# A change to a kernel

A Trainium2 kernel in raw Bass. Each change is traced through the code before it is run; then its result is given, and at the end why.

## The inputs

From the reference program:

~~~python
kernel_name = 'mk_decoder_preln_d2_seqx_r8_85d0f6'
~~~

The reference program's inputs, by name, type and shape:

~~~text
x: float32 [4, 256, 256]
ctx_512: float32 [4, 256, 64]
mask_SxS2_bk1: bool [256, 256]
mask_BxS2_bf0: bool [4, 256]
L0_attn_Wq: float32 [3, 256, 256]
L0_attn_Wk: float32 [3, 256, 256]
L0_attn_Wv: float32 [3, 256, 256]
L0_attn_fc_w: float32 [256, 256]
L0_attn_fc_b: float32 [256]
L0_xattn_W_k: float32 [64, 64]
L0_xattn_b_k: float32 [64]
L0_xattn_ln_gamma: float32 [256]
L0_xattn_ln_beta: float32 [256]
L0_ffn_W_up: float32 [16, 448, 256]
L0_ffn_W_gate: float32 [16, 448, 256]
L0_ffn_W_down: float32 [16, 256, 448]
L0_ffn_gate_inp: float32 [16, 256]
L1_attn_Wq: float32 [256, 256]
L1_attn_Wk: float32 [256, 256]
L1_attn_Wv: float32 [256, 256]
L1_attn_Wb: float32 [256, 16]
L1_attn_bb: float32 [16]
L1_attn_Wo: float32 [256, 256]
L1_xattn_Wq: float32 [64, 64]
L1_xattn_bq: float32 [64]
L1_xattn_Wk: float32 [64, 64]
L1_xattn_bk: float32 [64]
L1_ffn_gate_w: float32 [256, 64]
L1_ffn_gate_proj: float32 [64, 256, 96]
L1_ffn_up_proj: float32 [64, 256, 96]
L1_ffn_down_proj: float32 [64, 96, 256]
~~~

## The kernel

This version passes the check below. Parts that the changes do not touch are left out, as marked.

~~~python
from contextlib import ExitStack
import numpy as np
import concourse.bass as bass
from concourse import mybir
F32 = mybir.dt.float32
F32R = mybir.dt.float32r
BF16 = mybir.dt.bfloat16
F16 = mybir.dt.float16
I32 = mybir.dt.int32
U8 = mybir.dt.uint8
ALU = mybir.AluOpType
ACT = mybir.ActivationFunctionType
AX = mybir.AxisListType
P = 128
B, S, C = 4, 256, 256
TOKENS = B * S
TILES = TOKENS // P
TPB = S // P
KC = C // P
DC = 64
AH = 3
# ... lines 22 to 32 left out
def stage_semaphore(nc, k, name):
    semaphore = k.stage.enter_context(nc.semaphore(name))
# ... lines 35 to 46 left out
    def link(instruction):
        count[0] += 1
        instruction.then_inc(semaphore, 1)
        engine.wait_ge(semaphore, count[0])
# ... lines 51 to 55 left out
        link(dve.scalar_tensor_tensor(out=t, in0=out, scalar=-0.5, in1=out, op0=ALU.mult, op1=ALU.mult))
        link(dve.tensor_tensor(t, t, v, ALU.mult))
        link(dve.scalar_tensor_tensor(out=out, in0=t, scalar=1.5, in1=out, op0=ALU.add, op1=ALU.mult))
def split_matmul(pe, out, stationary, moving, start, stop):
    for n, (a, b) in enumerate(PASSES):
        last = pe.matmul(out, stationary[a], moving[b], start=start and n == 0, stop=stop and n == 2,
                         skip_group_check=True)
    return last
def prologue(nc, k, io, norm):
    ctx = k.ctx
    sb = lambda name, shape, dt: ctx.enter_context(nc.sbuf_tensor(name, shape, dt))
    sem = lambda name: stage_semaphore(nc, k, name)
    with ExitStack() as own:
        tmp = lambda name, shape, dt: own.enter_context(nc.sbuf_tensor(name, shape, dt))
        ctx_t = tmp("ctx_t", [DC + 1, TOKENS], F32)
# ... lines 71 to 79 stand in the diff
        fct = tmp("fct", [P, KC, C], F32)
# ... lines 81 to 89 stand in the diff
            def _(sp):
                sp.dma_start(ctx_t[0:DC, :], io["ctx_t"]).then_inc(loaded_ctx, 16)
                sp.dma_start(k.x[:], io["x"].rearrange("b (t p) c -> p (b t) c", p=P)).then_inc(x_in, 16)
                for tile, w, bias in ((wkv, io["x0_wt"], io["x0_b"]), (wqx, io["x1_wqt"], io["x1_bq"]), (wkx, io["x1_wkt"], io["x1_bk"])):
                    sp.dma_start(tile[0:DC, :], w).then_inc(loaded_ctx, 16)
                    sp.dma_start(tile[DC:DC + 1, :], bias.rearrange("(a n) -> a n", a=1)).then_inc(loaded_ctx, 16)
# ... lines 96 to 104 stand in the diff
                pool.wait_ge(ident_set, 1)
                pool.affine_select(out=k.ident[:], in_=k.ident[:], compare_op=ALU.not_equal, fill=1.0, base=0,
                                   pattern=[[-1, P]], channel_multiplier=1).then_inc(ident_set, 1)
            @block.tensor
            def _(pe):
                pe.wait_ge(loaded_ctx, 16 * 7)
                pe.wait_ge(ones_set, 1)
                for n, (kind, i) in enumerate(jobs):
                    bank = k.ps[:, n % 8, :]
                    if n >= 8:
                        pe.wait_ge(high_out, n - 7)
# ... lines 116 to 119 left out
                    if kind in (KVT, QX, KX):
                        w = {KVT: wkv, QX: wqx, KX: wkx}[kind]
                        last = pe.matmul(bank[0:DC, :], w[:], ctx_t[:, i * 512:(i + 1) * 512], start=True, stop=True)
                    elif kind == KV:
# ... lines 124 to 135 stand in the diff
                                left = (wq if kind == M_ else wv)[:, i, d, e * P:(e + 1) * P]
                                right = wk[:, i, d, :] if kind == M_ else fct[:, d, :]
                                last = pe.matmul(bank[:, e * C:(e + 1) * C], left, right, start=d == 0, stop=d == KC - 1)
                    last.then_inc(product, 1)
                pe.wait_ge(high_out, len(jobs))
# ... lines 141 to 144 left out
            def _(act):
                for n, (kind, i) in enumerate(jobs):
                    bank = k.ps[:, n % 8, :]
                    act.wait_ge(product, n + 1)
                    if kind in (KVT, QX, KX):
                        out = {KVT: k.kv_t, QX: q_x, KX: k_x}[kind]
# ... lines 151 to 159 stand in the diff
                    else:
                        act.activation(k.g_[0][:, i, :, :].rearrange("p a c -> p (a c)"), bank, ACT.Copy)\
                           .then_inc(high_out, 1)
                norm.split_high(act)
            @block.vector
            def _(dve):
                dve.memset(k.one[:], 1.0)
                dve.memset(ctx_t[DC:DC + 1, :], 1.0).then_inc(ones_set, 1)
                dve.wait_ge(x_in, 16)
                norm.normalise(dve)
                for n in splits:
                    kind, i = jobs[n]
                    dve.wait_ge(high_out, n + 1)
                    half = k.m_ if kind == M_ else k.g_
                    dve.scalar_tensor_tensor(
# ... lines 175 to 177 left out
                        op0=ALU.mult, op1=ALU.subtract).then_inc(low_out, 1)
                norm.split_low(dve)
def norm_tensors(nc, k, scope):
    k.norms += 1
    k.xn = scope.enter_context(nc.sbuf_tensor(f"xn_{k.norms}", [P, TILES, C], F32))
    k.xt = [scope.enter_context(nc.sbuf_tensor(f"xt{s}_{k.norms}", [P, KC, TOKENS], F32R)) for s in range(2)]
class LayerNorm:
    def __init__(self, nc, k, name):
        sem = lambda what: stage_semaphore(nc, k, f"{name}_{what}")
        self.k = k
        self.stats, self.step, self.normed = sem("stats"), sem("step"), sem("normed")
        self.turned, self.high_out, self.low_out = sem("turned"), sem("high"), sem("low")
    def normalise(self, dve):
        k, stats, normed = self.k, self.stats, self.normed
        st, mv, rstd, t = k.ln_stats, k.ln_mv, k.ln_rstd, k.ln_t
        link = make_link(dve, self.step)
# ... lines 194 to 201 left out
        for i in range(TILES):
            dve.tensor_scalar(k.xn[:, i, :], k.x[:, i, :], mv[:, i, 0:1], rstd[:, i:i + 1],
                              ALU.subtract, ALU.mult).then_inc(normed, 1)
    def split_low(self, dve):
        k, high_out, low_out = self.k, self.high_out, self.low_out
        for i in range(TILES):
            dve.wait_ge(high_out, i + 1)
            dve.tensor_tensor(k.xt[1][:, :, i * P:(i + 1) * P],
                              k.ps[:, i % 4, 0:KC * P].rearrange("p (a c) -> p a c", a=KC),
                              k.xt[0][:, :, i * P:(i + 1) * P].bitcast(F32), ALU.subtract).then_inc(low_out, 1)
# ... lines 212 to 220 left out
    def split_high(self, act):
        k, turned, high_out = self.k, self.turned, self.high_out
# ... lines 223 to 229 left out
        sem = lambda what: stage_semaphore(nc, k, f"{name}_{what}")
# ... lines 231 to 283 left out
def attention0(nc, k, io):
    sem = lambda what: stage_semaphore(nc, k, f"a0_{what}")
    with ExitStack() as own:
        tmp = lambda name, shape, dt: own.enter_context(nc.sbuf_tensor(name, shape, dt))
# ... lines 288 to 303 left out
        with nc.Block() as block:
# ... lines 305 to 314 left out
            def _(pe):
# ... lines 316 to 339 left out
                for n, (b, h) in enumerate(its):
                    if n >= 2:
                        pe.wait_ge(exped, n - 1)
                    for m in range(TPB):
                        for c in range(KC):
                            tok = b * S + m * P
# ... lines 346 to 352 left out
                    for m in range(TPB):
                        for c in range(KC):
                            tok = b * S + m * P
# ... lines 356 to 365 left out
            def _(act):
# ... lines 367 to 370 left out
                for n, (b, h) in enumerate(its):
# ... lines 372 to 382 left out
                    act.activation(e[0][:, n % 2, :, :], e32[:, n % 2, :, :], ACT.Copy).then_inc(e_high, 1)
            @block.vector
            def _(dve):
# ... lines 386 to 391 left out
                def add(b):
                    dve.wait_ge(summed, AH * (b + 1))
# ... lines 394 to 405 left out
                for n, (b, h) in enumerate(its):
# ... lines 407 to 418 left out
                    dve.tensor_tensor(v[1][:, n % 2, :, :], v32[:, n % 2, :, :], v[0][:, n % 2, :, :].bitcast(F32),
                                      ALU.subtract).then_inc(v_done, 1)
                    dve.wait_ge(e_high, n + 1)
                    dve.tensor_tensor(e[1][:, n % 2, :, :], e32[:, n % 2, :, :], e[0][:, n % 2, :, :].bitcast(F32),
                                      ALU.subtract).then_inc(e_low, 1)
# ... lines 424 to 426 left out
def cross0(nc, k, io, weights):
    sem = lambda what: stage_semaphore(nc, k, f"x0_{what}")
    with ExitStack() as own:
        tmp = lambda name, shape, dt: own.enter_context(nc.sbuf_tensor(name, shape, dt))
# ... lines 431 to 436 stand in the diff
        den = tmp("x0_den", [P, TILES], F32)
        rden = tmp("x0_rden", [P, TILES], F32)
# ... lines 439 to 445 stand in the diff
            def _(sp):
# ... lines 447 to 452 stand in the diff
            @block.tensor
            def _(pe):
                for b in range(B):
                    pe.wait_ge(whole, b + 1)
                    for c in range(KC):
                        last = pe.matmul(k.ps[0:DC, b, 0:S], k.kv[:, b * TPB + c, :], p32[:, c, b * S:(b + 1) * S],
                                         start=c == 0, stop=c == KC - 1)
                    last.then_inc(mid_product, 1)
                for b in range(B):
                    pe.wait_ge(mid_out, b + 1)
                    for t in range(TPB):
                        tok = b * S + t * P
# ... lines 465 to 476 stand in the diff
                                   accum_out=den[:, t:t + 1]).then_inc(exped, 1)
            @block.vector
            def _(dve):
                link = make_link(dve, step)
                for b in range(B):
                    tok = slice(b * S, (b + 1) * S)
                    dve.tensor_tensor(p32[:, :, tok], k.xt[0][:, :, tok].bitcast(F32), k.xt[1][:, :, tok].bitcast(F32),
# ... lines 484 to 496 left out
                for t in range(TILES):
                    dve.scalar_tensor_tensor(out=sim[:, t, :], in0=k.ps[:, 4 + t // TPB, (t % TPB) * S:(t % TPB + 1) * S],
                                             scalar=k.ln_mv[:, t, 0:1], in1=gamma[:], op0=ALU.subtract, op1=ALU.mult)\
                        .then_inc(scaled, 1)
                for t in range(TILES):
                    dve.wait_ge(scaled, t + 1)
# ... lines 503 to 513 left out
        last = dve.max(r.top8[:, t, :], logits[:, t, 0:width])
# ... lines 515 to 522 left out
        last = dve.match_replace(chosen[:, t, :], r.top8[:, t, :], logits[:, t, :], -r.least)
# ... lines 524 to 535 left out
PAIRS = E0 // 2
HALF = TOKENS // 2
def split_gate(pool, weights, experts):
    pool.wait_ge(weights.gate_in, 16)
    pool.tensor_tensor(weights.gate_s[0][:], weights.gate_w[:], weights.k.one[:].rearrange("p (a c) -> p a c", a=1)
                       .broadcast_to([P, KC, experts]), ALU.mult).then_inc(weights.gate_split, 1)
# ... lines 542 to 546 left out
        sem = lambda what: stage_semaphore(nc, k, f"e0_{what}")
        tmp = lambda name, shape, dt: own.enter_context(nc.sbuf_tensor(f"e0_{name}", shape, dt))
# ... lines 549 to 578 left out
def experts0(nc, k, io, weights):
    sem = lambda what: stage_semaphore(nc, k, f"e0_{what}")
    with ExitStack() as own:
        tmp = lambda name, shape, dt: own.enter_context(nc.sbuf_tensor(f"e0_{name}", shape, dt))
# ... lines 583 to 597 left out
        with nc.Block() as block:
# ... lines 599 to 618 left out
            def _(pe):
                pe.sem_inc(down_product, 16)
                with pe.Fori(0, PAIRS // 2) as i:
                    for j in range(2):
# ... lines 623 to 637 left out
                        for half in range(2):
                            pe.wait_ge(h_done, 28 * i + 14 * j + HP * (half + 1) + 2)
                            for t in range(TILES // 2):
                                pe.wait_ge(added, 16 * i + 8 * j + 4 * half + t + 1)
                                tok = slice(t * P, (t + 1) * P)
# ... lines 643 to 703 left out
HN, HD = 16, 16
BLOCK = 32
SLOT = 64
# ... lines 707 to 709 left out
LQ, LK, RK = range(3)
KK, QK = range(2)
def attention1(nc, k, io):
    sem = lambda what: stage_semaphore(nc, k, f"a1_{what}")
    with ExitStack() as own:
        tmp = lambda name, shape, dt: own.enter_context(nc.sbuf_tensor(f"a1_{name}", shape, dt))
# ... lines 716 to 730 left out
        e_turned, et_out, s_ready, s_turn, s_out = (sem("e_turned"), sem("et_out"), sem("s_ready"), sem("s_turn"),
# ... lines 732 to 735 left out
        r_product, r_ready, u_product, u_out = sem("r_product"), sem("r_ready"), sem("u_product"), sem("u_out")
# ... lines 737 to 739 left out
        diag_out, scaled, u_zeroed = sem("diag_out"), sem("scaled"), sem("u_zeroed")
# ... lines 741 to 745 left out
        with ExitStack() as first:
# ... lines 747 to 763 left out
            def prepare(pool):
# ... lines 765 to 780 left out
                pool.tensor_tensor(w[0][:], w32[:], k.one[:].rearrange("p (a c) -> p a c", a=1)
                                   .broadcast_to([P, KC, NW + VB]), ALU.mult).then_inc(w_split, 1)
                pool.wait_ge(w_split, 1)
                pool.tensor_tensor(w[1][:], w32[:], w[0][:].bitcast(F32), ALU.subtract).then_inc(w_split, 1)
            layernorm(nc, k, "ln3", fetch, prepare)
            with nc.Block() as block:
# ... lines 787 to 806 left out
                def _(act):
                    for t in range(TILES):
# ... lines 809 to 811 left out
                        act.activation(beta[:, t, :], k.ps[:, 2 * (t % 2) + 1, HN * HD:VB], ACT.Copy).then_inc(v_out, 1)
# ... lines 813 to 832 left out
        srow = tmp("srow", [P, B, HN, TPB], F32)
        s_turned = tmp("s_turned", [HN * TPB, P], F32)
        s_blk = tmp("s_blk", [P, BLOCK], F32)
        e = tmp("e", [P, 2, 2, E1COLS], F32)
        dg = tmp("dg", [P, HN, TPB, BLOCK], F32)
        blk_pad = tmp("blk", [P, BLOCK + 1, BLOCK], F32)
        blk = blk_pad[:, 0:BLOCK, :]
        prod = tmp("prod", [P, BLOCK * BLOCK], F32)
        u = tmp("u", [P, TPB, HN // 2, 4 * HD], F32)
        u_of = lambda t, h: u[:, t, h // 2, 3 * HD * (h % 2):3 * HD * (h % 2) + HD]
        u_padded = lambda t, h: u[:, t, h // 2, 2 * HD * (h % 2):2 * HD * (h % 2) + 2 * HD]
        rhs = tmp("rhs", [P, HN, HD], F32)
        ot = tmp("ot", [P, KC, S], F32)
# ... lines 846 to 851 stand in the diff
        STEPS = [("D", r, r + 1) for r in range(1, HB)]
        STEPS += [("W", 0, 3), ("W", 3, 6), ("W", 6, 9), ("W", 9, 13), ("W", 13, 16)]
        STEPS += [("Y", 0, 6), ("Y", 6, 10), ("Y", 10, 13), ("Y", 13, 16)]
# ... lines 855 to 857 left out
        SOLVE = {n: n - 6 for n in range(6, 14)}
        ATTEND = {0: range(0, 3), 1: range(3, 6), 2: range(6, 9), 3: range(9, 12), 4: range(12, 16)}
        INVERT_DEN, TURN_DEN, OUT_DEN, WEIGH_O, PROJECT, ADD = 0, 1, 2, 5, 6, 7
        with nc.Block() as block:
            @block.gpsimd
            def _(pool):
                pool.memset(slots[:, :, :, 3 * HD:SLOT], 0.0).then_inc(pads, 1)
                pool.memset(u[:], 0.0).then_inc(u_zeroed, 1)
                def slots_low(b, t, type_):
                    pool.wait_ge(slot_high, 3 * (TPB * b + t) + type_ + 1)
                    at = 1 if type_ == RK else 2
                    pool.tensor_tensor(slots[:, type_, :, at * HD:(at + 1) * HD], qk[:, TPB * b + t, min(type_, 1), :, :],
                                       slots[:, type_, :, 0:HD], ALU.subtract).then_inc(slot_done, 1)
                def diagonal(b, n):
# ... lines 872 to 875 left out
                    for q in range(P // BLOCK):
                        for t in range(TPB):
                            col = (2 * P if t else 0) + BLOCK * q
                            rows = slice(BLOCK * q, BLOCK * (q + 1))
                            pool.tensor_copy(dg[rows, head:head + 2, t, :], e[rows, at % 2, :, col:col + BLOCK])\
                                .then_inc(diag_out, 1)
                for b in range(B):
# ... lines 883 to 891 left out
                    pool.tensor_tensor(blk, blk, s_blk[:].rearrange("p (r o) -> p r o", o=1).broadcast_to([P, BLOCK, BLOCK]),
                                       ALU.mult).then_inc(scaled, 1)
# ... lines 894 to 897 left out
            def _(sp):
                for b in range(B):
                    sp.wait_ge(diag_out, 8 * (HN // 2) * (b + 1))
                    for t in range(TPB):
                        for q in range(P // BLOCK):
                            sp.dma_start(de[b, :, t, q, :, :].rearrange("h r c -> r h c"),
                                         dg[BLOCK * q:BLOCK * (q + 1), :, t, :]).then_inc(de_out, 16)
# ... lines 905 to 912 left out
                    sp.dma_start(s_blk[:], ds[b].rearrange("a (q r) -> (a q) r", q=P // BLOCK)).then_inc(s_in, 16)
                    sp.wait_ge(inverted, b + 1)
                    sp.dma_start(dy[b].rearrange("h t q c r -> (h t q) (c r)"),
# ... lines 916 to 922 stand in the diff
                                         dy[b, :, t, q, :, :].rearrange("h c r -> c h r")).then_inc(xt_in[b % 2], 16)
            @block.tensor
            def _(pe):
                def turn_slots(b, f):
                    t, type_, part = f // 6, f // 2 % 3, f % 2
                    if f < 2:
                        if b >= 1:
                            pe.wait_ge(et_out, 2 * PAIRS1 * b)
# ... lines 931 to 933 left out
                    for g in range(4):
                        last = pe.transpose(k.ps[:, 4 + f % 2, g * P:(g + 1) * P],
                                            slots[:, type_, :, :].rearrange("p h s -> p (h s)")
                                            [:, (4 * part + g) * P:(4 * part + g + 1) * P], k.ident[:])
                    last.then_inc(a_turned, 1)
                def scores(b, n):
# ... lines 940 to 944 left out
                    left = lt[LK if kind == KK else LQ]
                    for i in range(2):
                        g, rows = (head + i) // 2, slice(SLOT * i, SLOT * i + 3 * HD)
                        bank = k.ps[:, 2 * (at % 2) + i, :]
                        pe.matmul(bank[:, 0:P], left[rows, g, 0:P], lt[RK][rows, g, 0:P], start=True, stop=False,
                                  skip_group_check=True)
                        pe.matmul(bank[:, P:E1COLS], left[rows, g, P:S], lt[RK][rows, g, 0:S], start=False, stop=False,
                                  skip_group_check=True)
                    for i in range(2):
                        bank = k.ps[:, 2 * (at % 2) + i, :]
                        for col in (0, 2 * P):
                            last = pe.matmul(bank[:, col:col + P], identb[:], mask[kind][:], start=False, stop=True,
                                             skip_group_check=True)
                    last.then_inc(scored, 1)
                def turn_e(b, n):
                    at, kind, head = pair_of(b, n)
                    pe.wait_ge(exped, at + 1)
                    for i in range(2):
# ... lines 963 to 965 left out
                        else:
                            pe.wait_ge(et_out, m - 1)
# ... lines 968 to 971 left out
                def turn_s(b):
                    pe.wait_ge(s_ready, b + 1)
                    if b >= 2:
# ... lines 975 to 987 stand in the diff
                        if q > 0:
# ... lines 989 to 1017 stand in the diff
                    a = et[QK][b % 2]
                    for h in heads:
                        rows = slice(2 * HD * (h % 8 // 2), 2 * HD * (h % 8 // 2 + 1))
                        at = S * (h // 8)
                        pe.matmul(k.ps[rows, 7, at:at + S], u_padded(0, h), a[:, h, 0:S], start=h < 8 and h % 2 == 0,
                                  stop=False, skip_group_check=True)
                        last = pe.matmul(k.ps[rows, 7, at + P:at + S], u_padded(1, h), a[:, h, S:S + P], start=False,
                                         stop=True, skip_group_check=True)
                    if heads[-1] == HN - 1:
# ... lines 1027 to 1034 left out
                def project(b):
                    pe.wait_ge(o_ready, b + 1)
                    for t in range(TPB):
                        for c in range(KC):
                            last = pe.matmul(k.ps[:, 7, t * C:(t + 1) * C], ot[:, c, t * P:(t + 1) * P], wo[:, c, :],
                                             start=c == 0, stop=c == KC - 1, skip_group_check=True)
                    last.then_inc(wo_product, 1)
                pe.wait_ge(const_set, 10)
                for it in range(B + 2):
                    front, back, done = it, it - 1, it - 2
# ... lines 1045 to 1047 left out
                    for n in range(PAIRS1):
                        row = SOLVE[n] if 0 <= back < B and n in SOLVE else -1
                        if done >= 0 and n == PROJECT:
                            project(done)
# ... lines 1052 to 1062 stand in the diff
                            turn_den(done)
                        if front < B and n == 10:
                            turn_s(front)
                    if front < B:
                        turn_e(front, PAIRS1 - 1)
            @block.scalar
            def _(act):
                def slots_high(b, t, type_):
# ... lines 1071 to 1073 left out
                    out = slots[:, type_, :, 0:3 * HD].rearrange("p h (a d) -> p h a d", a=3)[:, :, 0:stride + 1:stride, :]
                    act.activation(out.bitcast(F32R), qk[:, TPB * b + t, min(type_, 1), :, :]
                                   .rearrange("p h (a d) -> p h a d", a=1).broadcast_to([P, HN, 2, HD]),
                                   ACT.Copy).then_inc(slot_high, 1)
                def exps(b, n):
                    at, kind, head = pair_of(b, n)
                    act.wait_ge(maxed, 2 * (at + 1))
                    if at >= 2:
                        act.wait_ge(e_turned, 2 * (at - 1))
                        if (at - 2) % PAIRS1 < HN // 2:
                            last_b, last_n = (at - 2) // PAIRS1, (at - 2) % PAIRS1
                            act.wait_ge(diag_out, 8 * (HN // 2 * last_b + last_n + 1))
                    for i in range(2):
                        bank = k.ps[:, 2 * (at % 2) + i, :]
                        for t, cols in ((0, slice(0, P)), (1, slice(P, E1COLS))):
                            last = act.activation(e[:, at % 2, i, cols], bank[:, cols], ACT.Exp,
                                                  bias=nmax[:, kind, head + i, t:t + 1],
                                                  accum_out=den[:, kind, b % 2, head + i, t:t + 1])
                    last.then_inc(exped, 1)
# ... lines 1093 to 1099 stand in the diff
                        act.wait_ge(e_turned, 2 * at + i + 1)
                        act.activation(et[kind][b % 2][:, head + i, :], k.ps[:, 4 + i, 0:E1COLS], ACT.Copy)\
                           .then_inc(et_out, 1)
                def out_slots(b, f):
                    t, type_, part = f // 6, f // 2 % 3, f % 2
                    if b >= 1 and f == 0:
                        act.wait_ge(scored, PAIRS1 * b)
                    act.wait_ge(a_turned, 12 * b + f + 1)
                    act.activation(lt[type_][:, 4 * part:4 * part + 4, t * P:(t + 1) * P],
                                   k.ps[:, 4 + f % 2, :].rearrange("p (g c) -> p g c", g=4), ACT.Copy)\
# ... lines 1110 to 1113 left out
                for it in range(B + 2):
# ... lines 1115 to 1120 left out
                    for n in range(PAIRS1):
                        if done >= 0 and n == OUT_DEN:
                            act.wait_ge(den_turned, done + 1)
                            act.activation(ot[:].rearrange("p c s -> p (c s)"), k.ps[:, 6, :], ACT.Copy).then_inc(den_out, 1)
# ... lines 1125 to 1132 left out
                        if n == 10:
# ... lines 1134 to 1136 left out
                            act.activation(s_turned[:], k.ps[0:HN * TPB, 7, 0:P], ACT.Copy).then_inc(s_out, 1)
# ... lines 1138 to 1140 left out
            def _(dve):
# ... lines 1142 to 1150 left out
                def factors(b):
                    dve.wait_ge(exped, PAIRS1 * b + HN // 2)
# ... lines 1153 to 1162 left out
                def invert(b, steps):
                    for kind, a, z in steps:
                        n = z - a
                        if (kind, a) == ("D", 1):
                            dve.wait_ge(scaled, b + 1)
                            if b >= 1:
                                dve.wait_ge(dy_out, 16 * b)
                        if kind == "D":
                            terms = prod[:, 0:2 * a * a].rearrange("p (g c j) -> p g c j", g=2, c=a)
                            left = inv_d[:, :, 0:a, 0:a]
                            right = l_d[:, :, a:a + 1, 0:a].broadcast_to([P, 2, a, a])
                            to, negate = inv_d[:, :, 0:a, a], True
                        elif kind == "W":
                            terms = prod[:, 0:n * HB * (HB - a)].rearrange("p (c j k) -> p c j k", c=n, j=HB)
                            left = inv[:, a:z, a:HB].rearrange("p c (o k) -> p c o k", o=1).broadcast_to([P, n, HB, HB - a])
                            right = blk[:, HB:BLOCK, a:HB].rearrange("p (o j) k -> p o j k", o=1)\
                                .broadcast_to([P, n, HB, HB - a])
                            to, negate = wt[:, a:z, :], False
                        else:
                            terms = prod[:, 0:HB * n * z].rearrange("p (c i j) -> p c i j", c=HB, i=n)
                            left = wt[:, :, 0:z].rearrange("p c (o j) -> p c o j", o=1).broadcast_to([P, HB, n, z])
                            right = inv[:, HB:HB + z, HB + a:HB + z].rearrange("p (o j) i -> p o i j", o=1)\
                                .broadcast_to([P, HB, n, z])
                            to, negate = inv[:, 0:HB, HB + a:HB + z], True
                        link(dve.tensor_tensor(terms, left, right, ALU.mult))
                        last = dve.tensor_reduce(to, terms, AX.X, ALU.add, negate=negate)
                        if (kind, z) == ("Y", HB):
# ... lines 1190 to 1213 stand in the diff
                        dve.wait_ge(wo_product, b)
                    for t in range(TPB):
                        last = dve.tensor_copy(
                            ot[:, :, t * P:(t + 1) * P].rearrange("p c (h d) -> p c h d", h=8),
                            rden[:, :, t:t + 1].rearrange("p (c h) o -> p c h o", c=KC).broadcast_to([P, KC, 8, HD]))
# ... lines 1219 to 1228 left out
                for it in range(B + 2):
                    front, back, done = it, it - 1, it - 2
                    if 0 <= back < B:
# ... lines 1232 to 1242 stand in the diff
                            weigh_o(done)
                        if done >= 0 and n == ADD:
                            add(done)
# ... lines 1246 to 1249 left out
                        if 0 <= back < B and n in BEFORE:
                            invert(back, BEFORE[n])
def cross1(nc, k, io, weights):
    sem = lambda what: stage_semaphore(nc, k, f"x1_{what}")
    with ExitStack() as own:
        tmp = lambda name, shape, dt: own.enter_context(nc.sbuf_tensor(f"x1_{name}", shape, dt))
# ... lines 1256 to 1265 left out
        def fetch(sp):
# ... lines 1267 to 1269 left out
            sp.dma_start(scores[:], k.scores_x).then_inc(loaded, 16)
            weights.fetch_first(sp)
        def prepare(pool):
            weights.clear_spread(pool)
            pool.wait_ge(mask_cast, 2)
            for b in range(B):
                pool.tensor_tensor(masked[:, TPB * b:TPB * (b + 1), :], query_32[:],
                                   key_32[:, b:b + 1, :].broadcast_to([P, TPB, S]), ALU.add).then_inc(mask_set, 1)
        def convert(act):
            act.wait_ge(mask_in, 32)
            act.activation(query_32[:], query_mask[:], ACT.Copy).then_inc(mask_cast, 1)
            act.activation(key_32[:], key_mask[:], ACT.Copy).then_inc(mask_cast, 1)
# ... lines 1282 to 1314 left out
class Experts1Weights:
    def __init__(self, nc, k, io, own):
        sem = lambda what: stage_semaphore(nc, k, f"e1_{what}")
        tmp = lambda name, shape, dt: own.enter_context(nc.sbuf_tensor(f"e1_{name}", shape, dt))
# ... lines 1319 to 1339 left out
    def prepare(self, pool):
        pool.wait_ge(self.spread_set, 1)
        for half in range(2):
            part = self.spread[half * E1:(half + 1) * E1, :].rearrange("p (e r) -> p e r", e=E1)
# ... lines 1344 to 1351 left out
def experts1(nc, k, io, out, weights):
    sem = lambda what: stage_semaphore(nc, k, f"e1_{what}")
    with ExitStack() as own:
        tmp = lambda name, shape, dt: own.enter_context(nc.sbuf_tensor(f"e1_{name}", shape, dt))
# ... lines 1356 to 1372 left out
        g_product, w_product, u_product = sem("g_product"), sem("w_product"), sem("u_product")
# ... lines 1374 to 1377 left out
        with nc.Block() as block:
# ... lines 1379 to 1396 left out
            def _(pe):
# ... lines 1398 to 1412 left out
                with pe.Fori(0, CHUNKS // RING) as i:
                    for j in range(RING):
                        n = RING * i + j
                        pe.wait_ge(cast_done, n + RING + 1)
                        for half in range(2):
                            tok = slice(half * HALF, (half + 1) * HALF)
# ... lines 1419 to 1437 left out
            def _(act):
# ... lines 1439 to 1442 left out
                for n in range(2):
                    act.activation(w_turned[:, n * 512:(n + 1) * 512], k.ps[:, 1 + n, :], ACT.Copy).then_inc(w_out, 1)
# ... lines 1445 to 1452 left out
            def _(dve):
# ... lines 1454 to 1457 left out
                dve.tensor_tensor(xb[:], k.xt[0][:].bitcast(F32), k.xt[1][:].bitcast(F32), ALU.add).then_inc(x_cast, 1)
# ... lines 1459 to 1465 left out
                dve.tensor_tensor(w_both[:, :, E1:2 * E1], r.w[:], w_high[:], ALU.subtract).then_inc(w_ready, 1)
                with dve.Fori(0, CHUNKS // RING) as i:
                    for j in range(RING):
                        for half in range(2):
                            n = 2 * j + half
                            tok = slice(half * HALF, (half + 1) * HALF)
# ... lines 1472 to 1476 left out
                            dve.wait_ge(u_product, 2 * RING * i + n + 1)
# ... lines 1478 to 1485 left out
def build_program(nc, io, out, upto=99):
    with ExitStack() as ctx:
        k = State(ctx)
        sb = lambda name, shape, dt: ctx.enter_context(nc.sbuf_tensor(name, shape, dt))
        k.ps = ctx.enter_context(nc.psum_tensor("ps", [P, 8, 512], F32))
# ... lines 1491 to 1498 left out
        k.scores_x = nc.dram_tensor("scores_x", (P, TILES, S), F32, kind="Internal").ap()
        k.scores_x_out = ctx.enter_context(nc.semaphore("scores_x_out"))
        with ExitStack() as early:
            norm_tensors(nc, k, early)
# ... lines 1503 to 1508 stand in the diff
                k.g_ = [sbf(f"g_{s}", [P, AH, KC, C], F32R) for s in range(2)]
                prologue(nc, k, io, LayerNorm(nc, k, "ln0"))
                if upto >= 1:
# ... lines 1512 to 1539 left out
def expert_pairs(w, down=False):
    pairs = w.reshape(PAIRS, 2, H0, C)
    rows = np.concatenate([pairs[:, 0, 0:384], pairs[:, 1, 0:384], pairs[:, 0, 384:], pairs[:, 1, 384:]], axis=1)
# ... lines 1543 to 1578 left out
def kernel(**inputs):
# ... lines 1580 to 1583 left out
    io = {
        name: nc.dram_tensor(f"in_{name}", a.shape, mybir.dt.from_np(a.dtype), kind="ExternalInput").ap()
# ... lines 1586 to 1590 left out
~~~

## The check

Each version is built for the chip and then run in the instruction-level simulator with its race detector on. The run must end, and the outputs must be finite and agree with the reference within bounds. A version can fail by a data race, a semaphore race, a deadlock, NaN or inf, wrong values, a read of memory that it has not written, or a refusal by the build. The simulator fills memory that was never written with NaN and refuses most reads of bytes that still belong to an earlier tile.

## Change 1, to the kernel above

~~~diff
--- before.py
+++ after.py
@@ -71,9 +71,7 @@
         wkv = tmp("wkv", [DC + 1, DC], F32)
         wqx = tmp("wqx", [DC + 1, DC], F32)
         wkx = tmp("wkx", [DC + 1, DC], F32)
-        q_x = tmp("q_x", [DC, TOKENS], F32)
-        k_x = tmp("k_x", [DC, TOKENS], F32)
-        scores_x = tmp("scores_x_sb", [P, TILES, S], F32)
+        q_x, k_x = k.q_x, k.k_x
         wq = tmp("wq", [P, AH, KC, C], F32)
         wk = tmp("wk", [P, AH, KC, C], F32)
         wv = tmp("wv", [P, AH, KC, C], F32)
@@ -81,9 +79,9 @@
         loaded_ctx, loaded_w, x_in = sem("loaded_ctx"), sem("loaded_w"), sem("x_in")
         ident_set = sem("ident_set")
         ones_set, product, high_out, low_out = sem("ones_set"), sem("pro_product"), sem("pro_high"), sem("pro_low")
-        KVT, KV, QX, KX, M_, G_, SC = range(7)
+        KVT, KV, QX, KX, M_, G_ = range(6)
         jobs = [(KVT, 0), (KVT, 1), (KV, 0), (QX, 0), (QX, 1), (KX, 0), (KX, 1)]
-        jobs += [(M_, h) for h in range(AH)] + [(G_, h) for h in range(AH)] + [(SC, b) for b in range(B)]
+        jobs += [(M_, h) for h in range(AH)] + [(G_, h) for h in range(AH)]
         splits = [n for n, (kind, _) in enumerate(jobs) if kind in (M_, G_)]
         with nc.Block() as block:
             @block.sync
@@ -96,9 +94,6 @@
                 for tile, w in ((wq, io["a0_wq"]), (wk, io["a0_wk"]), (wv, io["a0_wv"])):
                     sp.dma_start(tile[:], w.rearrange("h (k p) e -> p h k e", p=P)).then_inc(loaded_w, 16)
                 sp.dma_start(fct[:], io["a0_fct"].rearrange("(k p) c -> p k c", p=P)).then_inc(loaded_w, 16)
-                sp.wait_ge(high_out, len(jobs))
-                sp.dma_start(k.scores_x, scores_x[:]).then_inc(k.scores_x_out, 16)
-                sp.wait_ge(k.scores_x_out, 16)
             @block.gpsimd
             def _(pool):
                 pool.memset(k.ident[:], 0.0).then_inc(ident_set, 1)
@@ -124,12 +119,6 @@
                         for t in range(TILES):
                             last = pe.matmul(bank[:, t * DC:(t + 1) * DC], ctx_t[:, t * P:(t + 1) * P], wkv[:],
                                              start=True, stop=True)
-                    elif kind == SC:
-                        pe.wait_ge(high_out, 7)
-                        for t in range(TPB):
-                            tok = i * S + t * P
-                            last = pe.matmul(bank[:, t * S:(t + 1) * S], q_x[:, tok:tok + P],
-                                             k_x[:, i * S:(i + 1) * S], start=True, stop=True)
                     else:
                         for e in range(KC):
                             for d in range(KC):
@@ -151,9 +140,6 @@
                         act.activation(out[:, i * 512:(i + 1) * 512], bank[0:DC, :], ACT.Copy).then_inc(high_out, 1)
                     elif kind == KV:
                         act.activation(k.kv[:].rearrange("p t d -> p (t d)"), bank, ACT.Copy).then_inc(high_out, 1)
-                    elif kind == SC:
-                        act.activation(scores_x[:, i * TPB:(i + 1) * TPB, :].rearrange("p t s -> p (t s)"), bank,
-                                       ACT.Copy, scale=float(DC) ** -0.5).then_inc(high_out, 1)
                     elif kind == M_:
                         act.activation(k.m_[0][:, i, :, :].rearrange("p a c -> p (a c)"), bank, ACT.Copy,
                                        scale=float(C) ** -0.5).then_inc(high_out, 1)
@@ -431,6 +417,7 @@
         mid = tmp("x0_mid", [DC, TOKENS], F32)
         p32 = tmp("x0_p32", [P, KC, TOKENS], F32)
         sim = tmp("x0_sim", [P, TILES, S], F32)
+        scores_x = tmp("scores_x_sb", [P, TILES, S], F32)
         gamma = tmp("x0_gamma", [P, S], F32)
         beta = tmp("x0_beta", [P, S], F32)
         nmax = tmp("x0_nmax", [P, TILES], F32)
@@ -439,7 +426,7 @@
         loaded, whole, mid_product, mid_out = sem("loaded"), sem("whole"), sem("mid_product"), sem("mid_out")
         sim_product, stats, step, ready, exped, added = (sem("sim_product"), sem("stats"), sem("step"), sem("ready"),
                                                          sem("exped"), sem("added"))
-        scaled = sem("scaled")
+        scaled, scores_product, scores_out = sem("scaled"), sem("scores_product"), sem("scores_out")
         scale = float(C) ** -0.5
         with nc.Block() as block:
             @block.sync
@@ -447,6 +434,9 @@
                 for tile, row in ((gamma, io["x0_gamma"]), (beta, io["x0_beta"])):
                     sp.dma_start(tile[:], row.rearrange("(a n) -> a n", a=1).broadcast_to([P, S])).then_inc(loaded, 16)
                 weights.fetch_first(sp)
+                sp.wait_ge(scores_out, B)
+                sp.dma_start(k.scores_x, scores_x[:]).then_inc(k.scores_x_out, 16)
+                sp.wait_ge(k.scores_x_out, 16)
             @block.gpsimd
             def _(pool):
                 weights.split_first(pool)
@@ -465,12 +455,22 @@
                         last = pe.matmul(k.ps[:, 4 + b, t * S:(t + 1) * S], mid[:, tok:tok + P],
                                          k.kv_t[:, b * S:(b + 1) * S], start=True, stop=True)
                     last.then_inc(sim_product, 1)
+                for b in range(B):
+                    for t in range(TPB):
+                        tok = b * S + t * P
+                        last = pe.matmul(k.ps[:, b, t * S:(t + 1) * S], k.q_x[:, tok:tok + P],
+                                         k.k_x[:, b * S:(b + 1) * S], start=True, stop=True)
+                    last.then_inc(scores_product, 1)
             @block.scalar
             def _(act):
                 for b in range(B):
                     act.wait_ge(mid_product, b + 1)
                     act.activation(mid[:, b * S:(b + 1) * S], k.ps[0:DC, b, 0:S], ACT.Copy, scale=scale)\
                        .then_inc(mid_out, 1)
+                for b in range(B):
+                    act.wait_ge(scores_product, b + 1)
+                    act.activation(scores_x[:, b * TPB:(b + 1) * TPB, :].rearrange("p t s -> p (t s)"), k.ps[:, b, :],
+                                   ACT.Copy, scale=float(DC) ** -0.5).then_inc(scores_out, 1)
                 for t in range(TILES):
                     act.wait_ge(ready, t + 1)
                     act.activation(sim[:, t, :], sim[:, t, :], ACT.Exp, bias=nmax[:, t:t + 1],
@@ -846,6 +846,12 @@
         et = [[tmp(f"et{kind}{j}", [P, HN, E1COLS], F32) for j in range(2)] for kind in range(2)]
         xt = [tmp(f"xtri{j}", [P, TPB, HN, BLOCK], F32) for j in range(2)]
         PAIRS1 = HN
+        parts = lambda b: range(2) if b == B - 1 else range(1)
+        done_by = lambda b: 2 // len(parts(b))
+        heads_of = lambda b, part: range(HN * part // len(parts(b)), HN * (part + 1) // len(parts(b)))
+        bank_of = lambda part: 4 if part else 6
+        solved = lambda b, s, part: 2 * (8 * b + s - 1) + (part + 1) * done_by(b)
+        rest_solved = lambda b, s, part: 2 * (7 * b + s - 1) + (part + 1) * done_by(b)
         pair_of = lambda b, n: (PAIRS1 * b + n, n // (HN // 2), 2 * (n % (HN // 2)))
         HB = BLOCK // 2
         W_AT = 3 * HB * HB
@@ -916,7 +922,7 @@
                                  inv.rearrange("p c r -> p (c r)")).then_inc(dy_out, 16)
                     sp.wait_ge(dy_out, 16 * (b + 1))
                     if b >= 2:
-                        sp.wait_ge(u_product, 8 * (b - 1))
+                        sp.wait_ge(u_product, 16 * (b - 1))
                     for t in range(TPB):
                         for q in range(P // BLOCK):
                             sp.dma_start(xt[b % 2][BLOCK * q:BLOCK * (q + 1), t, :, :],
@@ -975,13 +981,13 @@
                         pe.wait_ge(added, b - 1)
                     pe.transpose(k.ps[0:HN * TPB, 7, 0:P], srow[:, b, :, :].rearrange("p h t -> p (h t)"), k.ident[:])\
                       .then_inc(s_turn, 1)
-                def solve_rest(b, s):
+                def solve_rest(b, s, part):
                     t, q = s // 4, s % 4
                     rows = slice(BLOCK * q, BLOCK * (q + 1))
                     if s == 0:
                         return
-                    pe.wait_ge(u_out, 8 * b + s)
-                    for h in range(HN):
+                    pe.wait_ge(u_out, solved(b, s, part))
+                    for h in heads_of(b, part):
                         terms = []
                         if t == 1:
                             terms.append((et[KK][b % 2][:, h, P + BLOCK * q:P + BLOCK * (q + 1)], u_of(0, h)))
@@ -989,29 +995,29 @@
                             col = (2 * P if t else 0) + BLOCK * q
                             terms.append((et[KK][b % 2][0:BLOCK * q, h, col:col + BLOCK], u_of(t, h)[0:BLOCK * q, :]))
                         for n, (left, right) in enumerate(terms):
-                            last = pe.matmul(k.ps[rows, 6, h * HD:(h + 1) * HD], left, right, start=n == 0,
+                            last = pe.matmul(k.ps[rows, bank_of(part), h * HD:(h + 1) * HD], left, right, start=n == 0,
                                              stop=n == len(terms) - 1, skip_group_check=True)
-                    last.then_inc(r_product, 1)
-                def solve_block(b, s):
+                    last.then_inc(r_product, done_by(b))
+                def solve_block(b, s, part):
                     t, q = s // 4, s % 4
                     rows = slice(BLOCK * q, BLOCK * (q + 1))
-                    if s == 0:
+                    if s == 0 and part == 0:
                         pe.wait_ge(xt_in[b % 2], 16 * 8 * (b // 2 + 1))
-                        pe.wait_ge(et_out, 2 * PAIRS1 * b + HN)
+                        pe.wait_ge(et_out, 2 * PAIRS1 * b + (HN if b < B - 1 else 2 * HN))
                         if b >= 1:
-                            pe.wait_ge(u_out, 8 * b)
+                            pe.wait_ge(u_out, 16 * b)
                             pe.wait_ge(o_product, b)
                             pe.wait_ge(den_out, b)
-                    else:
-                        pe.wait_ge(r_ready, 7 * b + s)
-                    for h in range(HN):
+                    if s > 0:
+                        pe.wait_ge(r_ready, rest_solved(b, s, part))
+                    for h in heads_of(b, part):
                         right = v[rows, TPB * b, h, :] if s == 0 else rhs[rows, h, :]
-                        last = pe.matmul(k.ps[rows, 6, 256 + h * HD:256 + (h + 1) * HD], xt[b % 2][rows, t, h, :], right,
-                                         start=True, stop=True, skip_group_check=True)
-                    last.then_inc(u_product, 1)
+                        last = pe.matmul(k.ps[rows, bank_of(part), 256 + h * HD:256 + (h + 1) * HD],
+                                         xt[b % 2][rows, t, h, :], right, start=True, stop=True, skip_group_check=True)
+                    last.then_inc(u_product, done_by(b))
                 def attend(b, heads):
                     if heads[0] == 0:
-                        pe.wait_ge(u_out, 8 * (b + 1))
+                        pe.wait_ge(u_out, 16 * (b + 1))
                         pe.wait_ge(et_out, 2 * PAIRS1 * (b + 1))
                         if b + 1 < B:
                             pe.wait_ge(s_out, b + 2)
@@ -1052,11 +1058,13 @@
                         if front < B:
                             scores(front, n)
                         if row >= 0:
-                            solve_rest(back, row)
+                            for part in parts(back):
+                                solve_rest(back, row, part)
                         if front < B and n >= 1:
                             turn_e(front, n - 1)
                         if row >= 0:
-                            solve_block(back, row)
+                            for part in parts(back):
+                                solve_block(back, row, part)
                         if done >= 0 and n in ATTEND:
                             attend(done, ATTEND[n])
                         if done >= 0 and n == TURN_DEN:
@@ -1093,7 +1101,7 @@
                 def out_e(b, n):
                     at, kind, head = pair_of(b, n)
                     if b >= 2 and n == 0:
-                        act.wait_ge(r_product, 7 * (b - 1))
+                        act.wait_ge(r_product, 14 * (b - 1))
                     if b >= 2 and n == HN // 2:
                         act.wait_ge(o_product, b - 1)
                     for i in range(2):
@@ -1190,24 +1198,27 @@
                             last.then_inc(inverted, 1)
                         else:
                             link(last)
-                def right_side(b, s):
+                def right_side(b, s, part):
                     t, q = s // 4, s % 4
                     rows = slice(BLOCK * q, BLOCK * (q + 1))
                     if s == 0:
                         return
-                    dve.wait_ge(r_product, 7 * b + s)
-                    f = srow[rows, b, :, t:t + 1].broadcast_to([BLOCK, HN, HD])
-                    link(dve.tensor_tensor(rhs[rows, :, :], k.ps[rows, 6, 0:HN * HD].rearrange("p (h d) -> p h d", h=HN), f,
+                    dve.wait_ge(r_product, rest_solved(b, s, part))
+                    heads = slice(heads_of(b, part)[0], heads_of(b, part)[-1] + 1)
+                    f = srow[rows, b, heads, t:t + 1].broadcast_to([BLOCK, len(heads_of(b, part)), HD])
+                    link(dve.tensor_tensor(rhs[rows, heads, :],
+                                           k.ps[rows, bank_of(part), 0:HN * HD].rearrange("p (h d) -> p h d", h=HN)[:, heads, :], f,
                                            ALU.mult))
-                    dve.tensor_tensor(rhs[rows, :, :], v[rows, TPB * b + t, :, :], rhs[rows, :, :], ALU.subtract)\
-                       .then_inc(r_ready, 1)
-                def out_u(b, s):
+                    dve.tensor_tensor(rhs[rows, heads, :], v[rows, TPB * b + t, heads, :], rhs[rows, heads, :],
+                                      ALU.subtract).then_inc(r_ready, done_by(b))
+                def out_u(b, s, part):
                     t, q = s // 4, s % 4
                     rows = slice(BLOCK * q, BLOCK * (q + 1))
-                    dve.wait_ge(u_product, 8 * b + s + 1)
-                    dve.tensor_copy(u[rows, t, :, :].rearrange("p g (a d) -> p g a d", a=4)[:, :, 0:4:3, :],
-                                    k.ps[rows, 6, 256:512].rearrange("p (g a d) -> p g a d", a=2, d=HD))\
-                       .then_inc(u_out, 1)
+                    dve.wait_ge(u_product, solved(b, s + 1, part))
+                    pairs = slice(heads_of(b, part)[0] // 2, (heads_of(b, part)[-1] + 1) // 2)
+                    dve.tensor_copy(u[rows, t, pairs, :].rearrange("p g (a d) -> p g a d", a=4)[:, :, 0:4:3, :],
+                                    k.ps[rows, bank_of(part), 256:512].rearrange("p (g a d) -> p g a d", a=2, d=HD)[:, pairs, :, :])\
+                       .then_inc(u_out, done_by(b))
                 def invert_den(b):
                     link(dve.reciprocal(rden[:], den[:, QK, b % 2, :, :]))
                     if b >= 1:
@@ -1232,11 +1243,13 @@
                         invert(back, IN_TURNS)
                     for n in range(PAIRS1):
                         if 0 <= back < B and n - 1 in SOLVE:
-                            out_u(back, SOLVE[n - 1])
+                            for part in parts(back):
+                                out_u(back, SOLVE[n - 1], part)
                         if front < B:
                             maxima(front, n)
                         if 0 <= back < B and n in SOLVE:
-                            right_side(back, SOLVE[n])
+                            for part in parts(back):
+                                right_side(back, SOLVE[n], part)
                         if done >= 0 and n == INVERT_DEN:
                             invert_den(done)
                         if done >= 0 and n == WEIGH_O:
@@ -1503,6 +1516,8 @@
             sbe = lambda name, shape, dt: early.enter_context(nc.sbuf_tensor(name, shape, dt))
             k.kv_t = sbe("kv_t", [DC, TOKENS], F32)
             k.kv = sbe("kv", [P, TILES, DC], F32)
+            k.q_x = sbe("q_x", [DC, TOKENS], F32)
+            k.k_x = sbe("k_x", [DC, TOKENS], F32)
             with ExitStack() as first:
                 sbf = lambda name, shape, dt: first.enter_context(nc.sbuf_tensor(name, shape, dt))
                 k.m_ = [sbf(f"m_{s}", [P, AH, KC, C], F32R) for s in range(2)]
~~~

### Trace

1. Hunks in order.
- Prologue allocations: `q_x`, `k_x` become aliases of `k.q_x`, `k.k_x`; `scores_x` leaves.
- Job list: `SC` goes, so there are 13 jobs instead of 17.
- Prologue sync: the `high_out` wait and the DRAM store go. PE and ACT: the `SC` branches go.
- `cross0`: gains `scores_x` (8 KiB per partition), semaphores `scores_product` and `scores_out`, a PE loop into banks 0 to 3, an ACT copy loop, and the store.
- `attention1`: new helpers `parts`, `done_by`, `heads_of`, `bank_of`, `solved`, `rest_solved`. The waits on `u_product`, `u_out`, `r_product`, `r_ready` are recounted. For b=3 the solve splits into heads 0–7 (bank 6) and 8–15 (bank 4).
- `build_program`: `k.q_x`, `k.k_x`, 4 KiB per partition each, in the early scope.

2. Prologue with 13 jobs. M_ and G_ are n=7..12, in banks 7,0,1,2,3,4. PE at n=8 waits `high_out` 1, and at n=12 waits 5, which frees banks 0 to 4 of KVT..QX. Both `pe.wait_ge(high_out, len(jobs))` and ACT's increments give 13. Did an `SC` job carry an order that is now missing? DVE's low pass still reads banks 0 to 3 for jobs 8 to 11, and the LayerNorm transposes use `i % 4`. The old SC jobs 13..16 landed in banks 5,6,7,0, so they never guarded banks 1 to 3. A guard for those must sit in lines 141–144, which are left out and unchanged. With `n - 8` below 7 always, no job now overwrites a split job's bank within the list. The removed `pe.wait_ge(high_out, 7)` ordered only the `q_x`/`k_x` reads, and these have moved too.

3. Who writes `k.q_x` and `k.k_x` before `cross0`? ACT does: `out[:, i * 512:(i + 1) * 512]` for i=0,1 fills all 1024 columns of 64 partitions, in the prologue's Block. The tensors are entered in `early` beside `k.kv`, before `prologue(...)` is called, and `k.kv` is read in the same `cross0`. Name and lifetime therefore agree.

4. Banks 0 to 3 in `cross0`. The earlier writes are `k.ps[0:DC, b, 0:S]`, read by ACT into `mid`. PE's second loop waits `mid_out` 1,2,3,4 before the new loop is issued, so every ACT read of those banks is complete. New trips: b=0 writes columns 0:256 and 256:512 of bank 0, each one matmul with `start=True`. The second start clears bits, not data (as the Trainium skill's PSUM page states), and nothing accumulates afterwards. The increment is on the t=1 matmul, and matmuls complete in program order. ACT waits `scores_product` b+1 and reads bank b while PE is in b+1. The printed DVE reads are of banks 4 to 7. No bank is shared.

5. Can `cross0` stall? ACT does four mids, four score copies, then waits `ready`. PE needs `whole` (DVE) and `mid_out` (ACT), and gives `sim_product` before the scores, so DVE reaches `ready` independently. Sync waits `scores_out` 4 = B, supplied by ACT, then stores and waits 16. The wait on `k.scores_x_out` keeps the source tile alive until the data have landed. The load in `cross1` comes later.

6. Space: +8 KiB in the early scope during attention0, and +16 KiB in `cross0`, while the prologue loses 8. The full totals cannot be formed from the printed lines.

7. Counts for b<3. `done_by`=2, part 0: `solved(b,s,0)` = 2(8b+s-1)+2 = 2(8b+s), and `rest_solved` = 2(7b+s). These are exactly double the old values, with increments of 2. Batch totals are 16 and 14, matching `16 * (b - 1)` on sync, `14 * (b - 1)` in `out_e`, and `16 * (b + 1)` in `attend`. Is an increment of 2 on an engine instruction accepted? The Trainium skill's overview names an increment of 1 for compute semaphores. The printed `then_inc` takes a count, and no printed line shows an engine instruction using more than 1. This stays a small residual doubt.

8. b=3 (it=4), first trip n=6. `solve_rest(3,0,·)` returns. `solve_block(3,0,0)` waits `u_out` 48, `o_product` 3, `den_out` 3 and `et_out` 96+32=128. It writes bank 6 and `u_product` becomes 49; part 1 writes bank 4 and it becomes 50. Is bank 4 free? Its other users are `turn_slots` and `turn_e` (`4 + f % 2`, `k.ps[:, 4 + i, ...]`), only for `front < B`. The last is `turn_e(3, 15)`, whose ACT readout makes `et_out` 128. The enlarged wait closes that, and part 1 follows it in PE order. In it=4 the printed tasks for `done` use banks 6 and 7.

9. n=7. DVE: `out_u(3,0,0)` waits `solved(3,1,0)`=49, reads bank 6, `u_out` 49; part 1 waits 50, reads bank 4, `u_out` 50. PE: `solve_rest(3,1,0)` waits 49, writes bank 6, `r_product` 43; part 1 waits 50, writes bank 4, 44. `right_side(3,1,0)` waits `rest_solved`=2·21+1=43, `r_ready` 43; part 1 gives 44. PE's `solve_block(3,1,0)` waits 43 and part 1 waits 44. Every wait is met by an earlier item on the other queue, so no cycle appears.

10. n=13, s=7. `solve_rest` waits `solved(3,7,·)` = 61, 62 and `r_product` reaches 55, 56. `u_product` ends at 63, 64. DVE at n=14 takes `out_u(3,7,·)` on 63, 64 and `u_out` ends at 64, which `attend(3)` needs.

11. Bank conflicts inside the split. While DVE reads bank 6 for part 0, PE may write bank 4 for part 1, and the reverse. PE returns to a part's bank only after that part's DVE read: `r_ready` comes after the linked PSUM read, and `u_out` is on the copy itself. Single-writer, in-order increments mean an odd value can be reached only by part 0.

12. Bytes. Part 0 writes `u` pairs 0:4 and `rhs` heads 0:8; part 1 writes 4:8 and 8:16. PE reads only `heads_of(b, part)`. `right_side(s)` rewrites `rhs` after `solve_rest(s)`, which follows `solve_block(s-1)` on PE. `u` for b=3 is rewritten only after `o_product` 3, through `u_product`.

13. Shapes. `srow[rows, b, heads, t:t+1]` is [32,8,1], broadcast to [32,8,16]; the PSUM view `[:, heads, :]` is [32,8,16]. `out_u`: both sides are [32,4,2,16] (8 groups when unsplit). SBUF inputs start in the same quadrant `rows`, with one PSUM input at most. Accumulation over terms finishes per head before the next `start`.

14. Does the 128 wait deadlock? It needs `turn_e(3,15)`, issued at the end of it=3, and ACT's matching `out_e`. ACT's calls are partly left out, but `attend(3)` already required 128, and printed ACT work at the start of it=4 needs only `turn_den` at n=1.

15. Weighing: no fault was found in the printed lines. The riskiest new access is part 1's matmul into bank 4, closed by `pe.wait_ge(et_out, 2 * PAIRS1 * b + (HN if b < B - 1 else 2 * HN))`. The residual risks are space and the increment of 2. The forecast is a pass.

Verdict before the run: it passes the check (chance of passing: 85 in 100).

### Result

The version passed the check.

## Why change 1 passed

A near version failed with a data race:

~~~text
PsumBankConflict: PSUM bank conflict (core 0): DVE READ(ps) and the earlier PE WRITE(ps) both use PSUM bank 6, partitions 0-31, and nothing orders them: the earlier instruction is PE instruction #5718 and engine DVE is only synchronized with PE instructions through #5710.
Prior Instruction I-6779 :  PE Matmult out=[dt.float32@ps_set+3568:[[4096, 32], [1, 16]]] in=[dt.float32@a1_v_set+1776:[[2048, 32], [1, 16]], dt.float32@a1_xtri1_set+480:[[1024, 32], [1, 32]]] start_tensor_calc=True stop_tensor_calc=True tile_size=(32, 32) tile_position=(0, 0)  update:S[a1_u_product]++1
[cut]
~~~

From that version to this one:

~~~diff
--- before.py
+++ after.py
@@ -850,4 +850,5 @@
         done_by = lambda b: 2 // len(parts(b))
         heads_of = lambda b, part: range(HN * part // len(parts(b)), HN * (part + 1) // len(parts(b)))
+        bank_of = lambda part: 4 if part else 6
         solved = lambda b, s, part: 2 * (8 * b + s - 1) + (part + 1) * done_by(b)
         rest_solved = lambda b, s, part: 2 * (7 * b + s - 1) + (part + 1) * done_by(b)
@@ -995,5 +996,5 @@
                             terms.append((et[KK][b % 2][0:BLOCK * q, h, col:col + BLOCK], u_of(t, h)[0:BLOCK * q, :]))
                         for n, (left, right) in enumerate(terms):
-                            last = pe.matmul(k.ps[rows, 6, h * HD:(h + 1) * HD], left, right, start=n == 0,
+                            last = pe.matmul(k.ps[rows, bank_of(part), h * HD:(h + 1) * HD], left, right, start=n == 0,
                                              stop=n == len(terms) - 1, skip_group_check=True)
                     last.then_inc(r_product, done_by(b))
@@ -1003,5 +1004,5 @@
                     if s == 0 and part == 0:
                         pe.wait_ge(xt_in[b % 2], 16 * 8 * (b // 2 + 1))
-                        pe.wait_ge(et_out, 2 * PAIRS1 * b + HN)
+                        pe.wait_ge(et_out, 2 * PAIRS1 * b + (HN if b < B - 1 else 2 * HN))
                         if b >= 1:
                             pe.wait_ge(u_out, 16 * b)
@@ -1012,6 +1013,6 @@
                     for h in heads_of(b, part):
                         right = v[rows, TPB * b, h, :] if s == 0 else rhs[rows, h, :]
-                        last = pe.matmul(k.ps[rows, 6, 256 + h * HD:256 + (h + 1) * HD], xt[b % 2][rows, t, h, :], right,
-                                         start=True, stop=True, skip_group_check=True)
+                        last = pe.matmul(k.ps[rows, bank_of(part), 256 + h * HD:256 + (h + 1) * HD],
+                                         xt[b % 2][rows, t, h, :], right, start=True, stop=True, skip_group_check=True)
                     last.then_inc(u_product, done_by(b))
                 def attend(b, heads):
@@ -1207,5 +1208,5 @@
                     f = srow[rows, b, heads, t:t + 1].broadcast_to([BLOCK, len(heads_of(b, part)), HD])
                     link(dve.tensor_tensor(rhs[rows, heads, :],
-                                           k.ps[rows, 6, 0:HN * HD].rearrange("p (h d) -> p h d", h=HN)[:, heads, :], f,
+                                           k.ps[rows, bank_of(part), 0:HN * HD].rearrange("p (h d) -> p h d", h=HN)[:, heads, :], f,
                                            ALU.mult))
                     dve.tensor_tensor(rhs[rows, heads, :], v[rows, TPB * b + t, heads, :], rhs[rows, heads, :],
@@ -1217,5 +1218,5 @@
                     pairs = slice(heads_of(b, part)[0] // 2, (heads_of(b, part)[-1] + 1) // 2)
                     dve.tensor_copy(u[rows, t, pairs, :].rearrange("p g (a d) -> p g a d", a=4)[:, :, 0:4:3, :],
-                                    k.ps[rows, 6, 256:512].rearrange("p (g a d) -> p g a d", a=2, d=HD)[:, pairs, :, :])\
+                                    k.ps[rows, bank_of(part), 256:512].rearrange("p (g a d) -> p g a d", a=2, d=HD)[:, pairs, :, :])\
                        .then_inc(u_out, done_by(b))
                 def invert_den(b):
~~~

The new risk is the b=3 split. `out_u` for part 0 waits only for `solved(3, 1, 0)` = 49, while PE goes straight on to part 1's `solve_block`. In the near version both parts used bank 6. Its message shows this: the earlier PE write at element 3568 of `ps` is bank 6, column 496 = 256 + 15·16, so head 15. `a1_v` offset 1776 is tile 6, head 15, and `a1_xtri1` offset 480 is t=0, head 15: b=3, s=0, part 1. DVE was synchronized through #5710, and #5718 lies eight later, which fits part 1's eight matmuls. The DVE read is likely `out_u(3, 0, 0)`; the message does not name its columns.

Disjoint columns do not help. The message counts bank and partitions, and the PSUM skill page says different addresses in one bank and quadrant still collide on the chip.

`bank_of = lambda part: 4 if part else 6` separates the parts in every PE write and DVE read. Bank 4 also serves the `et` turns, so the wait becomes `2 * HN` for b=3: 96 + 32 = 128, after ACT has read the last turn out. For b<3 there is one part, so the `u_product` wait covers all heads.

The trace in hindsight. The forecast was right. Step 11 decided it by separating banks 6 and 4, and step 8 closed bank 4's earlier users with the 128.

Step 12 is false in "PE reads only `heads_of(b, part)`": `attend(3, range(6, 9))` reads `u_padded` for heads of both parts. This is harmless, since `attend` first waits `u_out` 64. The counts in steps 7 to 10 recount correctly.

Step 2's guard for banks 0 to 3, step 8's `turn_slots` calls and part of step 14's ACT order rest on left-out lines. The pass settles step 6's space doubt and step 7's increment of 2 for the build and simulator, not for a chip.

To carry over. When a solve step is split into parts with separate semaphore counts, check that the part being read and the part being written lie in different PSUM banks (or quadrants), and that the newly borrowed bank's earlier readers have finished.
